# A change to a kernel

A Trainium2 kernel in raw Bass. Each change is traced through the code before it is run; then its result is given, and at the end why.

## The inputs

The reference program's inputs, by name, type and shape:

~~~text
x: float32 [8, 256, 256]
ctx_1024: float32 [8, 120, 256]
L0_xattn_Wq: float32 [256, 512]
L0_xattn_Wkv: float32 [256, 1024]
L0_xattn_null_kv: float32 [2, 64]
L0_xattn_ln_q_g: float32 [512]
L0_xattn_ln_q_b: float32 [512]
L0_xattn_ln_out_g: float32 [512]
L0_xattn_ln_out_b: float32 [512]
L0_xattn_Wout: float32 [512, 256]
L0_ffn_norm_weight: float32 [256]
L0_ffn_router_w: float32 [8, 256]
L0_ffn_router_b: float32 [8]
L0_ffn_fc1_w: float32 [8, 1024, 256]
L0_ffn_fc1_b: float32 [8, 1024]
L0_ffn_fc2_w: float32 [8, 256, 1024]
L0_ffn_fc2_b: float32 [8, 256]
~~~

## The kernel

This version passes the check below. Parts that the changes do not touch are left out, as marked.

~~~python
from contextlib import ExitStack
import concourse.bass as bass
from concourse import mybir
ALU = mybir.AluOpType
ACT = mybir.ActivationFunctionType
AX = mybir.AxisListType
F32 = mybir.dt.float32
F32R = mybir.dt.float32r
BF16 = mybir.dt.bfloat16
I32 = mybir.dt.int32
U32 = mybir.dt.uint32
P = 128
EPS = 1e-5
TOP_BIT = 30
FAR = 999.0
def steps(eng, n, stages, between=None):
    lag = max(l for l, _ in stages)
    head = lag + 2
    pairs = (n - max(0, *(-l for l, _ in stages)) - head) // 2
    def step(i):
        for l, stage in stages:
            if 0 <= i - l < n:
                stage(i - l, (i - l) % 2, (i - l) // 2)
    for i in range(head):
        step(i)
    if between:
        between()
    if pairs > 1:
        with eng.Fori(0, pairs) as j:
            for h in range(2):
                for l, stage in stages:
                    first = head + h - l
                    stage(2 * j + first, first % 2, j + first // 2)
    else:
        pairs = 0
    for i in range(head + 2 * pairs, n + lag):
        step(i)
def at_least(eng, sem, value):
    if isinstance(value, int) and value <= 0:
        return
    eng.wait_ge(sem, value)
def wait_apart(eng, sem, value, passes):
    at_least(eng, sem, value)
    if not isinstance(value, int):
        eng.sem_inc(passes)
def xattn_experts(nc, a, out, xn_dram):
    NB, NX, H = 8, 256, 256
    M = a["ctxT"].shape[-1]
    M1 = M + 1
    INNER = a["wq"].shape[-1]
    HEADS, HD = 8, INNER // 8
    C = INNER // P
    KH = H // P
    T = NB * NX
    NT = T // P
    E = a["w1T"].shape[0]
    FF = a["w1T"].shape[-1]
    FC = FF // P
    CAP = T // E
    CS = CAP // P
    ET = E * NT
    assert ET == P and CS == 2
    ctx = ExitStack()
    with ctx:
        def sb(name, shape, dt=F32):
            return ctx.enter_context(nc.sbuf_tensor(name, shape, dt))
        attention = ExitStack()
        def sba(name, shape, dt=F32):
            return attention.enter_context(nc.sbuf_tensor(name, shape, dt))
        def pb(name):
            return ctx.enter_context(nc.psum_tensor(name, [P, 512], F32))
        def sem(name):
            return ctx.enter_context(nc.semaphore(name))
        def sem2(name):
            return [sem(name + "_even"), sem(name + "_odd")]
        const = sb("const", [P, 5, P])
        ident, upper, group, before, ones = (const[:, i, :] for i in range(5))
# ... lines 78 to 99 left out
        xn = sb("xn", [P, 2, H])
        logit = sb("logit", [P, E, NT])
        lmax = sb("lmax", [P, NT])
        lsum = sb("lsum", [P, NT])
        lrec = sb("lrec", [P, NT])
        prob = sb("prob", [P, E, NT])
        probT = sb("probT", [P, P])
        hits = sb("hits", [P, 3, P], BF16)
# ... lines 108 to 118 left out
        slot = sb("slot", [P, P])
        gate = sb("gate", [P, E, NT])
        gsum = sb("gsum", [P, NT])
        grec = sb("grec", [P, NT])
        gres = sb("gres", [P, ET])
        list5 = sb("list5", [P, ET, 5], BF16)
        ghm = sb("ghm", [P, 2, CS])
        ge = sb("ge", [P, 2, CS])
        fields = sb("fields", [P, NT, 5], BF16)
        listed = sb("listed", [P, 2, CS, 5])
        idx = sb("idx", [P, 2, CS], I32)
# ... lines 130 to 176 left out
        attention.close()
        onehot = sb("onehot", [P, NT, CAP], BF16)
        xe = sb("xe", [P, 2, CS, H])
        xeT_hi = sb("xeT_hi", [P, KH, CAP], F32R)
# ... lines 181 to 186 left out
        bank = [pb(f"bank{i}") for i in range(8)]
# ... lines 188 to 226 left out
        s_xb = sem("s_xb")
        s_x1 = sem("s_x1")
        s_x1stat = sem("s_x1stat")
        s_r1 = sem("s_r1")
        s_xn = sem("s_xn")
        s_xst = sem2("s_xst")
        s_xnT = sem("s_xnT")
        s_xnTs = sem("s_xnTs")
        s_lg = sem("s_lg")
        s_logit = sem("s_logit")
        s_sm = sem("s_sm")
        s_lexp = sem("s_lexp")
# ... lines 239 to 263 left out
        s_sc = sem2("s_sc")
        s_pass_dve, s_pass_pool, s_pass_sp = sem("s_pass_dve"), sem("s_pass_pool"), sem("s_pass_sp")
        G = FC // 2
        def quarter(w, p, j):
            w = w[:] if p is None else w[:, p]
            rows, cols = w.shape[1], w.shape[2]
            if rows == KH:
                return w[:, j // 2, (j % 2) * (cols // 2):(j % 2 + 1) * (cols // 2)]
            return w[:, 2 * j:2 * j + 2, :]
        def bcast(ap, n):
            return ap.rearrange("(a n) -> a n", a=1).to_broadcast([P, n])
        PREP_BIAS = 1 + C
        PREP_GAIN = PREP_BIAS + 3 * KH + 1 + C
        PREP_DONE = PREP_GAIN + 1 + C + KH
        CONSTS = 9
        SM_PROB = 5
        ROUNDS = TOP_BIT // 2
        masks = bank[4][:, :].bitcast(BF16)
        SEL_RANKS, SEL_DONE = 2, 14
        def bit_counted(k):
            return 2 + 6 * k + 3
        BIT_MASKS = bit_counted(ROUNDS - 1) + 5
        early = ((wk[:], a["wk"]), (nullk[:], a["nullk"]), (wv[:], a["wv"]), (const[:], a["const"]))
        middle = ((wq[:], a["wq"]), (wo[:], a["wo"]), (go[:], a["go"]), (bo[:], a["bo"]), (nw[:], a["nw"]),
                  (rw[:], a["rw"]), (slots[:], bcast(a["slots"], CAP)), (tokid[:], a["tokid"]))
        late = ((gq[:], bcast(a["gq"], INNER)), (bq[:], bcast(a["bq"], INNER)), (rb[:], bcast(a["rb"], E)), (b1[:], a["b1"]),
                (b2[:].rearrange("p e h -> p (e h)"), bcast(a["b2"], E * H)),
                (more[:].rearrange("p k j -> p (k j)"), bcast(a["more"], 2 * TOP_BIT)))
        block = ctx.enter_context(nc.Block())
        @block.sync
        def _(sp):
            def ctx_load(b, p, r):
                wait_apart(sp, s_v, b - 1, s_pass_sp)
                sp.dma_start(cT[:, p], a["ctxT"][b]).then_inc(s_ctx[p], 16)
            def w_load(e, p, r):
                wait_apart(sp, s_w1l, 4 * e, s_pass_sp)
                sp.dma_start(w1[:], a["w1T"][e]).then_inc(s_w1, 16)
                wait_apart(sp, s_w2l, 4 * e, s_pass_sp)
                sp.dma_start(w2[:], a["w2T"][e]).then_inc(s_w2, 16)
            def x_load(t, p, r):
                wait_apart(sp, s_eps, 3 * (t - 1), s_pass_sp)
                wait_apart(sp, s_q, t - 1, s_pass_sp)
                sp.dma_start(xT[:, p], a["xT"][r][:, :, p * P:(p + 1) * P]).then_inc(s_x[p], 16)
                sp.dma_start(xs[:, p], a["x"][r][p * P:(p + 1) * P, :]).then_inc(s_x[p], 16)
            ctx_load(0, 0, 0)
            for dst, src in early:
                sp.dma_start(dst, src).then_inc(s_in, 16)
            for p in range(2):
                sp.dma_start(vs[M:M1, p, :], a["nullv"]).then_inc(s_null, 16)
            ctx_load(1, 1, 0)
            for dst, src in middle:
                sp.dma_start(dst, src).then_inc(s_mid, 16)
            for t in range(2):
                x_load(t, t, 0)
            for dst, src in late:
                sp.dma_start(dst, src).then_inc(s_late, 16)
            w_load(0, 0, 0)
            steps(sp, NB - 2, [(0, lambda b, p, r: ctx_load(b + 2, p, r + 1))])
            def xr_load(t, p, r):
                wait_apart(sp, s_x1, t - 1, s_pass_sp)
                sp.dma_start(xr[:, p], a["x"][r][p * P:(p + 1) * P, :]).then_inc(s_xr[p], 16)
            def x_store(t, p, r):
                sp.wait_ge(s_x1, t + 1)
                sp.dma_start(out[r][p * P:(p + 1) * P, :], x1[:, p]).then_inc(s_xst[p], 16)
                sp.wait_ge(s_xn, t + 1)
                sp.dma_start(xn_dram[r][p * P:(p + 1) * P, :], xn[:, p]).then_inc(s_xst[p], 16)
            steps(sp, NT, [(0, lambda t, p, r: None if isinstance(t, int) and t < 2 else x_load(t, p, r)),
                           (3, xr_load), (6, x_store)])
            steps(sp, E - 1, [(0, lambda e, p, r: w_load(e + 1, 1 - p, r + p))])
        @block.tensor
        def _(pe):
            K, V, TK, CKV = bank[0], bank[1], bank[2], bank[3]
            mean_q, mean_o, bias_o = bank[4], bank[5], bank[6]
            def k_and_v(b, p, r):
                pe.wait_ge(s_ctx[p], 16 * (r + 1))
                at_least(pe, s_kexp, b)
                for c in range(C):
                    for k in range(KH):
                        mm = pe.matmul(K[:, c * M:(c + 1) * M], wk[:, k, c * P:(c + 1) * P], cT[:, p, k, :],
                                       start=(k == 0), stop=(k == KH - 1))
                mm.then_inc(s_k, 1)
                at_least(pe, s_vs, b)
                for k in range(KH):
                    mm = pe.matmul(V[0:M, :], cT[:, p, k, :], wv[:, k, :], start=(k == 0), stop=(k == KH - 1))
                mm.then_inc(s_v, 1)
            def k_turn(b, p, r):
                pe.wait_ge(s_kexp, b + 1)
                at_least(pe, s_keTs, b)
                for c in range(C):
                    mm = pe.transpose(TK[0:M1, c * P:(c + 1) * P], kexp[:, p, c, :], ident)
                mm.then_inc(s_keT, 1)
            def k_times_v(b, p, r):
                pe.wait_ge(s_keTs, b + 1)
                pe.wait_ge(s_vs, b + 1)
                at_least(pe, s_kv, b)
                for c in range(C):
                    mm = pe.matmul(CKV[:, c * P:(c + 1) * P], keT[:, c * P:(c + 1) * P],
                                   vs[:, p, c * P:(c + 1) * P], start=True, stop=True)
                mm.then_inc(s_ctxkv, 1)
            def weight_means():
                pe.wait_ge(s_mid, 16 * len(middle))
                for k in range(KH):
                    mm = pe.matmul(mean_q[:, 0:INNER], ones, wq[:, k, :], start=(k == 0), stop=(k == KH - 1))
                mm.then_inc(s_mean, 1)
                pe.wait_ge(s_prep, PREP_BIAS)
                for c in range(C):
                    mm = pe.matmul(bias_o[:, 0:H], bow[:, c, :], wo[:, c, :], start=(c == 0), stop=(c == C - 1))
                mm.then_inc(s_mean, 1)
                pe.wait_ge(s_prep, PREP_GAIN)
                for c in range(C):
                    mm = pe.matmul(mean_o[:, 0:H], ones, wo[:, c, :], start=(c == 0), stop=(c == C - 1))
                mm.then_inc(s_mean, 1)
            pe.wait_ge(s_in, 16 * len(early))
            pe.wait_ge(s_null, 32)
            steps(pe, NB, [(1, k_turn), (0, k_and_v), (1, k_times_v)], weight_means)
            Q, O = bank[0:2], bank[2:4]
            TQ, TO, W, X = bank[4:8]
            def queries(t, p, r):
                pe.wait_ge(s_x[p], 32 * (r + 1))
                at_least(pe, s_u, t - 1)
                for k in range(KH):
                    mm = pe.matmul(Q[p][:, :], xT[:, p, k, :], wq[:, k, :], start=(k == 0), stop=(k == KH - 1))
                mm.then_inc(s_q, 1)
            def q_turn(t, p, r):
                pe.wait_ge(s_qe, t + 1)
                at_least(pe, s_qTs, t)
                for c in range(C):
                    mm = pe.transpose(TQ[:, c * P:(c + 1) * P], zq[:, p, c * P:(c + 1) * P], ident)
                mm.then_inc(s_qT, 1)
            def attend(t, p, r):
                pe.wait_ge(s_qTs, t + 1)
                if isinstance(t, int) and t < 2:
                    pe.wait_ge(s_kv, NB)
                at_least(pe, s_os, t - 1)
                for c in range(C):
                    mm = pe.matmul(O[p][:, c * P:(c + 1) * P], qT[:, c * P:(c + 1) * P], kv[:, r, c, :],
                                   start=True, stop=True)
                mm.then_inc(s_o, 1)
            def o_turn(t, p, r):
                pe.wait_ge(s_os, t + 1)
                at_least(pe, s_oTs, t)
                for c in range(C):
                    mm = pe.transpose(TO[:, c * P:(c + 1) * P], os_[:, p, c * P:(c + 1) * P], ident)
                mm.then_inc(s_oT, 1)
            def project(t, p, r):
                pe.wait_ge(s_oTs, t + 1)
                at_least(pe, s_x1, t)
                for c in range(C):
                    mm = pe.matmul(W[:, 0:H], oT[:, c * P:(c + 1) * P], wo[:, c, :],
                                   start=(c == 0), stop=(c == C - 1))
                mm.then_inc(s_w, 1)
            def xn_turn(t, p, r):
                pe.wait_ge(s_xn, t + 1)
                at_least(pe, s_logit, t)
                for k in range(KH):
                    mm = pe.transpose(X[:, k * P:(k + 1) * P], xn[:, p, k * P:(k + 1) * P], ident)
                mm.then_inc(s_xnT, 1)
            def route(t, p, r):
                pe.wait_ge(s_xnTs, t + 1)
                for k in range(KH):
                    mm = pe.matmul(X[:, H:H + E], xnT[:, k * P:(k + 1) * P], rw[:, k, :],
                                   start=(k == 0), stop=(k == KH - 1))
                mm.then_inc(s_lg, 1)
            pe.wait_ge(s_kexp, NB)
            pe.wait_ge(s_vs, NB)
            pe.wait_ge(s_prep, PREP_DONE)
            steps(pe, NT, [(5, xn_turn), (2, q_turn), (3, o_turn), (0, queries), (2, attend), (3, project),
                           (5, route)])
            SEL = bank[0]
            pe.wait_ge(s_sm, SM_PROB)
            pe.transpose(SEL[:, 0:P], prob[:].rearrange("p e t -> p (e t)"), ident).then_inc(s_pT, 1)
            for k in range(ROUNDS):
                pe.wait_ge(s_bit, bit_counted(k))
                pe.matmul(bank[1][:, 0:4], groupb, count[:], start=True, stop=True).then_inc(s_cnt, 1)
            pe.wait_ge(s_bit, BIT_MASKS)
            for m in range(2):
                mm = pe.transpose(masks[:, m * P:(m + 1) * P], mask[:, m, :], identb)
            mm.then_inc(s_mT, 1)
            pe.wait_ge(s_sel, SEL_RANKS)
            pe.matmul(bank[2][:, 0:P], upperb, maskT[:, 0, :], start=True, stop=False)
            pe.matmul(bank[2][:, 0:P], rowsb[:, 0, :], beforeb, start=False, stop=True).then_inc(s_rank, 1)
            pe.matmul(bank[3][:, 0:P], upperb, maskT[:, 1, :], start=True, stop=False)
            pe.matmul(bank[3][:, 0:P], rowsb[:, 1, :], beforeb, start=False, stop=False)
            pe.matmul(bank[3][:, 0:P], rowsb[:, 0, :], groupb, start=False, stop=True).then_inc(s_rank, 1)
            LIST, XE = bank[0], bank[1]
            HB, Y = bank[2:6], bank[6:8]
            def lists(e, p, r):
                pe.wait_ge(s_oh, (NT + 1) * (e + 1))
                at_least(pe, s_idx, 4 * e)
                for s in range(CS):
                    for t in range(NT):
                        mm = pe.matmul(LIST[:, 5 * s:5 * s + 5], onehot[:, t, s * P:(s + 1) * P],
                                       fields[:, t, :],
                                       start=(t == 0), stop=(t == NT - 1))
                mm.then_inc(s_il, 1)
            def xe_turn(e, p, r):
                pe.wait_ge(s_xe[p], 32 * (r + 1))
                at_least(pe, s_xes, 2 * KH * e)
                for s in range(CS):
                    for k in range(KH):
                        mm = pe.transpose(XE[:, k * CAP + s * P:k * CAP + (s + 1) * P],
                                          xe[:, p, s, k * P:(k + 1) * P], ident)
                mm.then_inc(s_xeT, 1)
            def first(e, p, r):
                pe.wait_ge(s_xes, 2 * KH * (e + 1))
                pe.wait_ge(s_w1l, 4 * (e + 1))
                for g in range(G):
                    at_least(pe, s_hm, G * e + g - 3)
                    for f in range(2 * g, 2 * g + 2):
                        into = HB[g % 4][:, (f % 2) * CAP:(f % 2 + 1) * CAP]
                        col = slice(f * P, (f + 1) * P)
                        for k in range(KH):
                            pe.matmul(into, w1_hi[:, p, k, col], xeT_lo[:, k, :], start=(k == 0), stop=False)
                            pe.matmul(into, w1_hi[:, p, k, col], xeT_hi[:, k, :], start=False, stop=False)
                            mm = pe.matmul(into, w1_lo[:, p, k, col], xeT_hi[:, k, :], start=False,
                                           stop=(k == KH - 1))
                    mm.then_inc(s_h, 1)
            def second(s, e, p):
                at_least(pe, s_yb, CS * e + s - 1)
                for f in range(FC):
                    if s == 0 and f == 0:
                        pe.wait_ge(s_w2l, 4 * (e + 1))
                    if s == 0 and f % 2 == 0:
                        pe.wait_ge(s_hml, G * e + f // 2 + 1)
                    col = slice(s * P, (s + 1) * P)
# ... lines 489 to 493 left out
            pe.wait_ge(s_sel, SEL_DONE)
            steps(pe, E, [(0, lists), (1, first), (1, lambda e, p, r: second(0, e, p)), (0, xe_turn),
                          (1, lambda e, p, r: second(1, e, p))])
        @block.vector
        def _(dve):
            K, CKV = bank[0], bank[3]
# ... lines 500 to 535 left out
            def k_max(b, p, r):
                dve.wait_ge(s_k, b + 1)
                at_least(dve, s_kexp, b - 1)
                dve.tensor_reduce(nkmax0[:, p, :], K[:, 0:C * M].rearrange("q (c m) -> q c m", c=C), AX.X,
                                  ALU.max, negate=True).then_inc(s_kneg, 1)
                dve.wait_ge(s_kneg, 3 * b + 1)
                dve.tensor_tensor(nkmax[:, p, :], nkmax0[:, p, :], nnullk[:], ALU.min).then_inc(s_kneg, 1)
                dve.wait_ge(s_kneg, 3 * b + 2)
                dve.tensor_tensor(nulld[:, p, :], nkmax[:, p, :], nullk[:], ALU.add).then_inc(s_kneg, 1)
            def kv_scale(b, p, r):
# ... lines 546 to 560 left out
                ins.then_inc(s_kv, 1)
            steps(dve, NB, [(0, k_max), (1, kv_scale)], weights)
            Q, O = bank[0:2], bank[2:4]
            W, X = bank[6:8]
            heads = "q (h d) -> q h d"
            def x_stats(t, p, r):
                dve.wait_ge(s_x[p], 32 * (r + 1))
                dve.bn_stats(statx[:, p, :], xs[:, p, :]).then_inc(s_eps, 1)
                wait_apart(dve, s_eps, 3 * t + 1, s_pass_dve)
                dve.bn_aggr(mvx[:, p, :], statx[:, p, :]).then_inc(s_eps, 1)
                dve.wait_ge(s_eps, 3 * t + 2)
                dve.tensor_scalar(epsx[:, p, :], mvx[:, p, 1:2], EPS, EPS, ALU.add, ALU.mult).then_inc(s_eps, 1)
            def q_var(t, p, r):
                dve.wait_ge(s_sq, t + 1)
                dve.wait_ge(s_eps, 3 * t + 3)
                at_least(dve, s_rq, t - 1)
                dve.scalar_tensor_tensor(out=varq[:, p, :], in0=sumsq[:, p, :], scalar=1.0 / INNER,
                                         in1=epsx[:, p, :], op0=ALU.mult, op1=ALU.add).then_inc(s_var, 1)
            def q_norm(t, p, r):
                dve.wait_ge(s_rq, t + 1)
                at_least(dve, s_qT, t - 1)
                dve.scalar_tensor_tensor(out=zq[:, p, :], in0=Q[p][:, :], scalar=rq[:, p, :], in1=gq[:],
                                         op0=ALU.mult, op1=ALU.mult).then_inc(s_u, 1)
            def q_max(t, p, r):
                dve.wait_ge(s_zb, t + 1)
                at_least(dve, s_qe, t - 1)
                dve.tensor_reduce(nqmax[:, p, :], zq[:, p, :].rearrange(heads, d=HD), AX.X, ALU.max, negate=True)\
                   .then_inc(s_qmax, 1)
            def q_rec(t, p, r):
                dve.wait_ge(s_qe, t + 1)
                dve.reciprocal(qrec[:, p, :], qsum[:, p, :]).then_inc(s_qrec, 1)
            def o_scale(t, p, r):
                dve.wait_ge(s_o, t + 1)
                dve.wait_ge(s_qrec, t + 1)
                at_least(dve, s_oT, t - 1)
                at_least(dve, s_ro, t - 1)
                dve.tensor_tensor(os_[:, p, :].rearrange(heads, d=HD), O[p][:, :].rearrange(heads, d=HD),
                                  qrec[:, p, :].unsqueeze(2).to_broadcast([P, HEADS, HD]), ALU.mult)\
                   .then_inc(s_os, 1)
                dve.wait_ge(s_os, t + 1)
                dve.bn_stats(stato[:, p, :], os_[:, p, :]).then_inc(s_ostat, 1)
                wait_apart(dve, s_ostat, 3 * t + 1, s_pass_dve)
                dve.bn_aggr(mvo[:, p, :], stato[:, p, :]).then_inc(s_ostat, 1)
                dve.wait_ge(s_ostat, 3 * t + 2)
                dve.tensor_scalar(varo[:, p, :], mvo[:, p, 1:2], EPS, None, ALU.add).then_inc(s_ostat, 1)
            def residual(t, p, r):
                dve.wait_ge(s_w, t + 1)
                dve.wait_ge(s_ro, t + 1)
                dve.wait_ge(s_xb, t + 1)
                at_least(dve, s_r1, 2 * (t - 1))
                at_least(dve, s_xn, t - 1)
                at_least(dve, s_xst[p], 32 * r)
                dve.scalar_tensor_tensor(out=x1[:, p, :], in0=W[:, 0:H], scalar=ro[:, p, :], in1=xr[:, p, :],
                                         op0=ALU.mult, op1=ALU.add).then_inc(s_x1, 1)
                dve.wait_ge(s_x1, t + 1)
                dve.bn_stats(stat1[:, p, :], x1[:, p, :]).then_inc(s_x1stat, 1)
                wait_apart(dve, s_x1stat, 3 * t + 1, s_pass_dve)
                dve.bn_aggr(mv1[:, p, :], stat1[:, p, :]).then_inc(s_x1stat, 1)
                dve.wait_ge(s_x1stat, 3 * t + 2)
                dve.tensor_scalar(var1[:, p, :], mv1[:, p, 1:2], 1.0 + EPS, EPS * EPS, ALU.mult, ALU.add)\
                   .then_inc(s_x1stat, 1)
            def take_logits(t, p, r):
                dve.wait_ge(s_lg, t + 1)
                dve.tensor_tensor(logit[:, :, t], X[:, H:H + E],
                                  rb[:], ALU.add).then_inc(s_logit, 1)
            dve.wait_ge(s_late, 16 * len(late))
            dve.wait_ge(s_prep, PREP_DONE)
            steps(dve, NT, [(1, q_norm), (4, residual), (1, q_max), (0, x_stats), (0, q_var), (2, q_rec),
                            (2, o_scale), (5, take_logits)])
            by_tile = "q e t -> q t e"
            dve.wait_ge(s_logit, NT)
            dve.tensor_reduce(lmax[:], logit[:].rearrange(by_tile), AX.X, ALU.max).then_inc(s_sm, 1)
            dve.wait_ge(s_sm, 1)
            dve.tensor_tensor(logit[:], logit[:], lmax[:].unsqueeze(1).to_broadcast([P, E, NT]), ALU.subtract)\
               .then_inc(s_sm, 1)
            dve.wait_ge(s_lexp, 1)
            dve.tensor_reduce(lsum[:], prob[:].rearrange(by_tile), AX.X, ALU.add).then_inc(s_sm, 1)
            dve.wait_ge(s_sm, 3)
            dve.reciprocal(lrec[:], lsum[:]).then_inc(s_sm, 1)
            dve.wait_ge(s_sm, 4)
            dve.tensor_tensor(prob[:], prob[:], lrec[:].unsqueeze(1).to_broadcast([P, E, NT]), ALU.mult)\
               .then_inc(s_sm, 1)
            dve.wait_ge(s_pT, 1)
            dve.tensor_copy(probT[:], bank[0][:, 0:P]).then_inc(s_bit, 1)
            dve.tensor_copy(trial[:, 0, :], more[:, 0, :]).then_inc(s_bit, 1)
            for k in range(ROUNDS):
                now, nxt = trial[:, k % 2, :], trial[:, (k + 1) % 2, :]
                dve.wait_ge(s_bit, bit_counted(k) - 3)
                with nc.allow_low_precision("counts up to 128 are exact in bfloat16"):
                    for j in range(1, 4):
                        dve.tensor_scalar(hits[:, j - 1, :], probT[:], now[:, j:j + 1].bitcast(F32), 0.0, ALU.is_ge,
                                          ALU.add, accum_out=count[:, j:j + 1]).then_inc(s_bit, 1)
                further = more[:, min(k + 1, ROUNDS - 1), :]
                dve.tensor_tensor(cand[:], now.unsqueeze(1).to_broadcast([P, 4, 4]),
                                  further.unsqueeze(2).to_broadcast([P, 4, 4]), ALU.bitwise_or).then_inc(s_bit, 1)
                dve.wait_ge(s_cnt, k + 1)
                dve.wait_ge(s_bit, bit_counted(k) + 1)
                dve.scalar_tensor_tensor(out=reached[:], in0=bank[1][:, 0:4].unsqueeze(1).to_broadcast([P, 4, 4]),
                                         scalar=CAP - 0.5, in1=cand[:].bitcast(F32), op0=ALU.is_ge, op1=ALU.mult)\
                   .then_inc(s_bit, 1)
                dve.wait_ge(s_bit, bit_counted(k) + 2)
                dve.tensor_reduce(nxt.bitcast(F32), reached[:], AX.X, ALU.max).then_inc(s_bit, 1)
            threshold = trial[:, (TOP_BIT // 2) % 2, 0:1].bitcast(F32)
            dve.wait_ge(s_bit, bit_counted(ROUNDS - 1) + 3)
            dve.tensor_scalar(mask[:, 0, :], probT[:], threshold, 0.0, ALU.is_gt, ALU.add,
                              accum_out=rows[:, 0:1]).then_inc(s_bit, 1)
            dve.tensor_scalar(mask[:, 1, :], probT[:], threshold, 0.0, ALU.is_equal, ALU.add,
                              accum_out=rows[:, 1:2]).then_inc(s_bit, 1)
            dve.wait_ge(s_bit, BIT_MASKS)
            dve.tensor_copy(rowsb[:], rows[:].unsqueeze(2).to_broadcast([P, 2, P])).then_inc(s_sel, 1)
            dve.wait_ge(s_mT, 1)
            dve.tensor_copy(maskT[:], masks[:, 0:2 * P].rearrange("q (m n) -> q m n", m=2)).then_inc(s_sel, 1)
            dve.wait_ge(s_sel, 2)
            dve.wait_ge(s_rank, 2)
            dve.scalar_tensor_tensor(out=slotg[:], in0=bank[2][:, 0:P], scalar=-FAR, in1=maskT[:, 0, :],
                                     op0=ALU.add, op1=ALU.mult).then_inc(s_sel, 1)
            dve.scalar_tensor_tensor(out=slote[:], in0=bank[3][:, 0:P], scalar=-FAR, in1=maskT[:, 1, :],
                                     op0=ALU.add, op1=ALU.mult).then_inc(s_sel, 1)
            dve.wait_ge(s_sel, 4)
            dve.scalar_tensor_tensor(out=slot[:], in0=slotg[:], scalar=FAR, in1=slote[:],
                                     op0=ALU.add, op1=ALU.add).then_inc(s_sel, 1)
            dve.wait_ge(s_sel, 5)
            def one_hots(e, tiles):
                at_least(dve, s_il, e)
                for t in tiles:
                    dve.tensor_scalar(onehot[:, t, :], slotsb[:], slot[:, bass.ds(e * NT + t, 1)], None,
                                      ALU.is_equal).then_inc(s_oh, 1)
            def take_fields(e, p, r):
                at_least(dve, s_il, e)
                dve.tensor_copy(fields[:], list5[:, bass.ds(e * NT, NT), :]).then_inc(s_oh, 1)
            flat = gate[:].rearrange("q e t -> q (e t)")
            dve.scalar_tensor_tensor(out=flat, in0=slot[:], scalar=CAP - 0.5,
# ... lines 693 to 704 left out
            dve.wait_ge(s_sel, 9)
            dve.tensor_tensor(gate[:], gate[:], grec[:].unsqueeze(1).to_broadcast([P, E, NT]), ALU.mult)\
               .then_inc(s_sel, 1)
            one_hots(0, range(8, 10))
# ... lines 709 to 719 left out
            LIST, XE, Y = bank[0], bank[1], bank[6:8]
            def take_lists(e, p, r):
                dve.wait_ge(s_il, e + 1)
                at_least(dve, s_sc[p], 32 * r)
                dve.tensor_copy(listed[:, p, :, :], LIST[:, 0:5 * CS].rearrange("q (s f) -> q s f", f=5))\
                   .then_inc(s_idx, 1)
                dve.wait_ge(s_idx, 4 * e + 1)
                dve.tensor_tensor(idx[:, p, :], listed[:, p, :, 0], listed[:, p, :, 1], ALU.add).then_inc(s_idx, 1)
                dve.tensor_tensor(ghm[:, p, :], listed[:, p, :, 2], listed[:, p, :, 3], ALU.add).then_inc(s_idx, 1)
                dve.wait_ge(s_idx, 4 * e + 3)
                dve.tensor_tensor(ge[:, p, :], ghm[:, p, :], listed[:, p, :, 4], ALU.add).then_inc(s_idx, 1)
            def split_xe(e, p, r):
                dve.wait_ge(s_xeT, e + 1)
                at_least(dve, s_h, G * e)
                for k in range(KH):
                    dve.tensor_scalar(xeT_hi[:, k, :], XE[:, k * CAP:(k + 1) * CAP], nw[:, k:k + 1], None,
                                      ALU.mult).then_inc(s_xes, 1)
                for k in range(KH):
                    dve.wait_ge(s_xes, 2 * KH * e + k + 1)
                    dve.scalar_tensor_tensor(out=xeT_lo[:, k, :], in0=XE[:, k * CAP:(k + 1) * CAP],
                                             scalar=nw[:, k:k + 1], in1=xeT_hi[:, k, :].bitcast(F32),
                                             op0=ALU.mult, op1=ALU.subtract).then_inc(s_xes, 1)
            def split_hm(e, g):
                dve.wait_ge(s_hmh, G * e + g + 1)
                dve.tensor_tensor(hm_lo[:, 2 * g:2 * g + 2, :], hm[:, 2 * g:2 * g + 2, :],
                                  hm_hi[:, 2 * g:2 * g + 2, :].bitcast(F32), ALU.subtract).then_inc(s_hml, 1)
            def w1_low(e, p, r):
                if isinstance(e, int) and e < 2:
                    return
                for j in range(4):
                    dve.wait_ge(s_w1h, 4 * e + j + 1)
                    dve.tensor_tensor(quarter(w1_lo, p, j), quarter(w1, None, j),
                                      quarter(w1_hi, p, j).bitcast(F32), ALU.subtract).then_inc(s_w1l, 1)
            def add_bias(s, e, p):
                dve.wait_ge(s_y, CS * e + s + 1)
                if s == 0:
                    at_least(dve, s_ys, CS * (e - 1))
                dve.tensor_tensor(yb[:, p, s, :], Y[s][:, 0:H], b2[:, e, :], ALU.add).then_inc(s_yb, 1)
            stages = [(0, take_lists)]
            for g in range(G):
                stages += [(1, lambda e, p, r, g=g: split_hm(e, g)),
                           (-1, lambda e, p, r, g=g: one_hots(e, range(2 * g, 2 * g + 2)))]
            stages += [(1, lambda e, p, r: add_bias(0, e, p)), (-1, lambda e, p, r: one_hots(e, range(2 * G, NT))),
                       (-1, take_fields), (0, split_xe), (1, lambda e, p, r: add_bias(1, e, p)), (-1, w1_low)]
            dve.wait_ge(s_sel, SEL_DONE)
            take_fields(0, 0, 0)
            steps(dve, E, stages)
        @block.scalar
        def _(act):
            K, V, TK = bank[0], bank[1], bank[2]
            def k_exp(b, p, r):
                act.wait_ge(s_kneg, 3 * (b + 1))
                at_least(act, s_keT, b - 1)
                at_least(act, s_ksum, 2 * (b - 1))
                for c in range(C):
                    act.activation(kexp[:, p, c, 0:M], K[:, c * M:(c + 1) * M], ACT.Exp,
                                   bias=nkmax[:, p, c:c + 1], accum_out=ksum[:, p, c:c + 1])
                act.activation(kexp[:, p, :, M], nulld[:, p, :], ACT.Exp).then_inc(s_kexp, 1)
            def v_copy(b, p, r):
                act.wait_ge(s_v, b + 1)
                at_least(act, s_ctxkv, b - 1)
                act.activation(vs[0:M, p, :], V[0:M, :], ACT.Copy).then_inc(s_vs, 1)
            def keT_copy(b, p, r):
                act.wait_ge(s_keT, b + 1)
                at_least(act, s_ctxkv, b)
                act.activation(keT[:], TK[0:M1, :], ACT.Copy).then_inc(s_keTs, 1)
            act.wait_ge(s_null, 32)
            steps(act, NB, [(1, keT_copy), (0, k_exp), (0, v_copy)])
            Q = bank[0:2]
            TQ, TO, W, X = bank[4:8]
            def q_squares(t, p, r):
                act.wait_ge(s_q, t + 1)
                at_least(act, s_var, t - 1)
                act.activation(squares[:, p, :], Q[p][:, :], ACT.Square, accum_out=sumsq[:, p, :]).then_inc(s_sq, 1)
            def q_exp(t, p, r):
                act.wait_ge(s_qmax, t + 1)
                at_least(act, s_qrec, t - 1)
                for h in range(HEADS):
                    part = zq[:, p, h * HD:(h + 1) * HD]
                    ins = act.activation(part, part, ACT.Exp, bias=nqmax[:, p, h:h + 1],
                                         accum_out=qsum[:, p, h:h + 1])
                ins.then_inc(s_qe, 1)
            def qT_copy(t, p, r):
                act.wait_ge(s_qT, t + 1)
                at_least(act, s_o, t)
                act.activation(qT[:], TQ[:, :], ACT.Copy).then_inc(s_qTs, 1)
            def oT_copy(t, p, r):
                act.wait_ge(s_oT, t + 1)
                at_least(act, s_w, t)
                act.activation(oT[:], TO[:, :], ACT.Copy).then_inc(s_oTs, 1)
            def xn_scale(t, p, r):
                act.wait_ge(s_r1, 2 * (t + 1))
                act.wait_ge(s_x1, t + 1)
                at_least(act, s_xnT, t - 1)
                at_least(act, s_xst[p], 32 * r)
                act.activation(xn[:, p, :], x1[:, p, :], ACT.Identity, bias=nm1[:, p, :], scale=r1[:, p, :]).then_inc(s_xn, 1)
            def xnT_copy(t, p, r):
                act.wait_ge(s_xnT, t + 1)
                at_least(act, s_lg, t)
                act.activation(xnT[:], X[:, 0:H], ACT.Copy).then_inc(s_xnTs, 1)
            steps(act, NT, [(5, xnT_copy), (2, qT_copy), (3, oT_copy), (4, xn_scale), (0, q_squares),
                            (1, q_exp)])
            act.wait_ge(s_sm, 2)
            act.activation(prob[:], logit[:], ACT.Exp).then_inc(s_lexp, 1)
            def w1_high(e, p, r):
                for j in range(4):
                    if j == 0:
                        act.wait_ge(s_w1, 16 * (e + 1))
                        at_least(act, s_h, G * (e - 1))
                    act.activation(quarter(w1_hi, p, j), quarter(w1, None, j), ACT.Copy).then_inc(s_w1h, 1)
            def w2_high(e, p, r):
                for j in range(4):
                    if j == 0:
                        act.wait_ge(s_w2, 16 * (e + 1))
                        at_least(act, s_y, CS * (e - 1))
                    act.activation(quarter(w2_hi, p, j), quarter(w2, None, j), ACT.Copy).then_inc(s_w2h, 1)
            for e in range(2):
                w1_high(e, e, 0)
                w2_high(e, e, 0)
            HB = bank[2:6]
            def gelu(e, g):
                act.wait_ge(s_h, G * e + g + 1)
                at_least(act, s_hml, G * (e - 1) + g + 1)
                for f in range(2 * g, 2 * g + 2):
                    ins = act.activation(hm[:, f, :], HB[g % 4][:, (f % 2) * CAP:(f % 2 + 1) * CAP], ACT.Gelu,
                                         bias=b1[:, bass.ds(e, 1), f])
                ins.then_inc(s_hm, 1)
            def hm_high(e, g):
                act.wait_ge(s_hm, G * e + g + 1)
                if g == 0:
                    at_least(act, s_y, CS * e)
                act.activation(hm_hi[:, 2 * g:2 * g + 2, :], hm[:, 2 * g:2 * g + 2, :], ACT.Copy)\
                   .then_inc(s_hmh, 1)
            def weigh(e, p, r):
                for s in range(CS):
                    act.wait_ge(s_yb, CS * e + s + 1)
                    if s == 0:
                        at_least(act, s_sc[p], 32 * r)
                    act.activation(ys[:, p, s, :], yb[:, p, s, :], ACT.Copy, scale=ge[:, p, s:s + 1])\
                       .then_inc(s_ys, 1)
            def later(split):
                return lambda e, p, r: None if isinstance(e, int) and e < 2 else split(e, p, r)
            stages = [(1, lambda e, p, r: gelu(e, 0))]
            for g in range(1, G):
                stages += [(1, lambda e, p, r, g=g: gelu(e, g)), (1, lambda e, p, r, g=g: hm_high(e, g - 1))]
            stages += [(1, lambda e, p, r: hm_high(e, G - 1)), (0, later(w2_high)), (-1, later(w1_high)), (1, weigh)]
            steps(act, E, stages)
        @block.gpsimd
        def _(pool):
            pool.memset(mhalf[:], -0.5).then_inc(s_const, 1)
            pool.memset(count[:, 0:1], float(P)).then_inc(s_const, 1)
            pool.memset(kv[:], 0.0).then_inc(s_const, 1)
            pool.wait_ge(s_in, 16 * len(early))
            for i in range(4):
                pool.tensor_copy(constb[:, i, :], const[:, i, :]).then_inc(s_const, 1)
            pool.wait_ge(s_mid, 16 * len(middle))
            pool.tensor_copy(slotsb[:], slots[:]).then_inc(s_const, 1)
            pool.tensor_copy(list5[:, :, 0:2], tokid[:]).then_inc(s_const, 1)
            def q_root(t, p, r):
                pool.wait_ge(s_var, t + 1)
                at_least(pool, s_u, t - 1)
                pool.tensor_tensor(rq[:, p, :], varq[:, p, :], mhalf[:, 0:1], ALU.pow).then_inc(s_rq, 1)
            def q_bias(t, p, r):
                pool.wait_ge(s_u, t + 1)
                pool.tensor_tensor(zq[:, p, :], zq[:, p, :], bq[:], ALU.add).then_inc(s_zb, 1)
            def o_root(t, p, r):
                pool.wait_ge(s_ostat, 3 * (t + 1))
                at_least(pool, s_x1, t - 1)
                pool.tensor_tensor(ro[:, p, :], varo[:, p, :], mhalf[:, 0:1], ALU.pow).then_inc(s_ro, 1)
            def x_bias(t, p, r):
                pool.wait_ge(s_xr[p], 16 * (r + 1))
                pool.tensor_tensor(xr[:, p, :], xr[:, p, :], bout[:], ALU.add).then_inc(s_xb, 1)
            def x1_root(t, p, r):
                pool.wait_ge(s_x1stat, 3 * (t + 1))
                at_least(pool, s_xn, t - 1)
                pool.tensor_tensor(r1[:, p, :], var1[:, p, :], mhalf[:, 0:1], ALU.pow).then_inc(s_r1, 1)
                wait_apart(pool, s_r1, 2 * t + 1, s_pass_pool)
                pool.tensor_scalar(nm1[:, p, :], mv1[:, p, 0:1], r1[:, p, :], -1.0, ALU.mult, ALU.mult)\
                    .then_inc(s_r1, 1)
            pool.wait_ge(s_late, 16 * len(late))
            pool.wait_ge(s_const, CONSTS)
            pool.wait_ge(s_prep, PREP_DONE)
            steps(pool, NT, [(1, q_bias), (4, x1_root), (3, x_bias), (0, q_root), (2, o_root)])
            xn_rows = xn_dram.rearrange("b n h -> (b n) h")
            out_rows = out.rearrange("b n h -> (b n) h")
            def gather(e, p, r):
                at_least(pool, s_xeT, e - 1)
                wait_apart(pool, s_idx, 4 * (e + 1), s_pass_pool)
                for s in range(CS):
                    pool.indirect_dma_start(
                        xe[:, p, s, :], None, xn_rows,
                        bass.IndirectOffsetOnAxis(ap=idx[:, p, s:s + 1].bitcast(U32), axis=0)).then_inc(s_xe[p], 16)
            def scatter(e, p, r):
                if p == 0:
                    at_least(pool, s_sc[1], 32 * r)
                else:
                    pool.wait_ge(s_sc[0], 32 * (r + 1))
                wait_apart(pool, s_ys, CS * (e + 1), s_pass_pool)
                for s in range(CS):
                    pool.indirect_dma_start(
                        out_rows, bass.IndirectOffsetOnAxis(ap=idx[:, p, s:s + 1].bitcast(U32), axis=0),
                        ys[:, p, s, :], None, compute_op=ALU.add).then_inc(s_sc[p], 16)
            def w1_low(e, p, j):
                pool.wait_ge(s_w1h, 4 * e + j + 1)
                pool.tensor_tensor(quarter(w1_lo, p, j), quarter(w1, None, j), quarter(w1_hi, p, j).bitcast(F32),
                                   ALU.subtract).then_inc(s_w1l, 1)
            def w2_low(e, p, r):
                for j in range(4):
                    pool.wait_ge(s_w2h, 4 * e + j + 1)
                    pool.tensor_tensor(quarter(w2_lo, p, j), quarter(w2, None, j),
                                       quarter(w2_hi, p, j).bitcast(F32), ALU.subtract).then_inc(s_w2l, 1)
            for e in range(2):
                for j in range(4):
                    w1_low(e, e, j)
                w2_low(e, e, 0)
            for p in range(2):
                pool.wait_ge(s_xst[p], 32 * (NT // 2))
            steps(pool, E, [(2, scatter), (0, gather),
                            (0, lambda e, p, r: None if isinstance(e, int) and e < 2 else w2_low(e, p, r))])
            for p in range(2):
                pool.wait_ge(s_sc[p], 32 * (E // 2))
def build(nc, args, out):
    xn_dram = nc.dram_tensor("xn_rows", (8, 256, 256), F32, kind="Internal").ap()
    xattn_experts(nc, args, out, xn_dram)
def kernel(**inputs):
    import numpy as _np
    import concourse.bacc as _bacc
    from concourse import mybir as _mybir
    from concourse.bass_utils import run_bass_kernel_spmd as _run
    i = {k: _np.asarray(v) for k, v in inputs.items()}
    part = _np.arange(128)
    tile_of, expert_of = part % 16, part // 16
    same = expert_of[:, None] == expert_of[None, :]
    const = _np.stack([_np.eye(128), part[:, None] < part[None, :], same,
                       same & (tile_of[:, None] < tile_of[None, :]), _np.full((128, 128), 1 / 256)], 1)
    tokid = _np.stack([_np.broadcast_to(part[:, None], (128, 128)),
                       _np.broadcast_to(128 * tile_of[None, :], (128, 128))], 2)
    more = _np.array([[j << (28 - 2 * k) for j in range(4)] for k in range(15)], _np.int32).reshape(-1)
    wkv = i["L0_xattn_Wkv"]
    def rows(w):
        return w.reshape(-1, 128, w.shape[-1]).transpose(1, 0, 2)
    named = {
# ... lines 962 to 967 left out
        "nullk": _np.tile(i["L0_xattn_null_kv"][0], 2)[:, None].repeat(4, 1),
        "nullv": _np.tile(i["L0_xattn_null_kv"][1], 8)[None, :],
# ... lines 970 to 988 left out
    for name, value in named.items():
        value = _np.ascontiguousarray(value)
        arrays[f"in_{name}_dram"] = value
        args[name] = nc.dram_tensor(f"in_{name}_dram", value.shape, _mybir.dt.from_np(value.dtype),
                                    kind="ExternalInput").ap()
    out = nc.dram_tensor("out_0_dram", (8, 256, 256), F32, kind="ExternalOutput").ap()
# ... lines 995 to 998 left out
~~~

## The check

Each version is built for the chip and then run in the instruction-level simulator with its race detector on. The run must end, and the outputs must be finite and agree with the reference within bounds. A version can fail by a data race, a semaphore race, a deadlock, NaN or inf, wrong values, a read of memory that it has not written, or a refusal by the build. The simulator fills memory that was never written with NaN and refuses most reads of bytes that still belong to an earlier tile.

## Change 1, to the kernel above

~~~diff
--- before.py
+++ after.py
@@ -322,13 +322,14 @@
             def xr_load(t, p, r):
                 wait_apart(sp, s_x1, t - 1, s_pass_sp)
                 sp.dma_start(xr[:, p], a["x"][r][p * P:(p + 1) * P, :]).then_inc(s_xr[p], 16)
-            def x_store(t, p, r):
+            def x1_store(t, p, r):
                 sp.wait_ge(s_x1, t + 1)
                 sp.dma_start(out[r][p * P:(p + 1) * P, :], x1[:, p]).then_inc(s_xst[p], 16)
+            def xn_store(t, p, r):
                 sp.wait_ge(s_xn, t + 1)
                 sp.dma_start(xn_dram[r][p * P:(p + 1) * P, :], xn[:, p]).then_inc(s_xst[p], 16)
             steps(sp, NT, [(0, lambda t, p, r: None if isinstance(t, int) and t < 2 else x_load(t, p, r)),
-                           (3, xr_load), (6, x_store)])
+                           (5, xr_load), (7, x1_store), (8, xn_store)])
             steps(sp, E - 1, [(0, lambda e, p, r: w_load(e + 1, 1 - p, r + p))])
         @block.tensor
         def _(pe):
@@ -414,12 +415,13 @@
                 mm.then_inc(s_w, 1)
             def xn_turn(t, p, r):
                 pe.wait_ge(s_xn, t + 1)
-                at_least(pe, s_logit, t)
+                at_least(pe, s_xnTs, t)
                 for k in range(KH):
                     mm = pe.transpose(X[:, k * P:(k + 1) * P], xn[:, p, k * P:(k + 1) * P], ident)
                 mm.then_inc(s_xnT, 1)
             def route(t, p, r):
                 pe.wait_ge(s_xnTs, t + 1)
+                at_least(pe, s_logit, t)
                 for k in range(KH):
                     mm = pe.matmul(X[:, H:H + E], xnT[:, k * P:(k + 1) * P], rw[:, k, :],
                                    start=(k == 0), stop=(k == KH - 1))
@@ -427,8 +429,8 @@
             pe.wait_ge(s_kexp, NB)
             pe.wait_ge(s_vs, NB)
             pe.wait_ge(s_prep, PREP_DONE)
-            steps(pe, NT, [(5, xn_turn), (2, q_turn), (3, o_turn), (0, queries), (2, attend), (3, project),
-                           (5, route)])
+            steps(pe, NT, [(4, o_turn), (7, xn_turn), (0, queries), (3, attend), (2, q_turn), (7, route),
+                           (4, project)])
             SEL = bank[0]
             pe.wait_ge(s_sm, SM_PROB)
             pe.transpose(SEL[:, 0:P], prob[:].rearrange("p e t -> p (e t)"), ident).then_inc(s_pT, 1)
@@ -625,8 +627,8 @@
                                   rb[:], ALU.add).then_inc(s_logit, 1)
             dve.wait_ge(s_late, 16 * len(late))
             dve.wait_ge(s_prep, PREP_DONE)
-            steps(dve, NT, [(1, q_norm), (4, residual), (1, q_max), (0, x_stats), (0, q_var), (2, q_rec),
-                            (2, o_scale), (5, take_logits)])
+            steps(dve, NT, [(1, q_norm), (5, residual), (0, x_stats), (1, q_max), (2, q_rec), (3, o_scale),
+                            (0, q_var), (7, take_logits)])
             by_tile = "q e t -> q t e"
             dve.wait_ge(s_logit, NT)
             dve.tensor_reduce(lmax[:], logit[:].rearrange(by_tile), AX.X, ALU.max).then_inc(s_sm, 1)
@@ -817,8 +819,8 @@
                 act.wait_ge(s_xnT, t + 1)
                 at_least(act, s_lg, t)
                 act.activation(xnT[:], X[:, 0:H], ACT.Copy).then_inc(s_xnTs, 1)
-            steps(act, NT, [(5, xnT_copy), (2, qT_copy), (3, oT_copy), (4, xn_scale), (0, q_squares),
-                            (1, q_exp)])
+            steps(act, NT, [(2, q_exp), (4, oT_copy), (7, xnT_copy), (0, q_squares), (6, xn_scale),
+                            (2, qT_copy)])
             act.wait_ge(s_sm, 2)
             act.activation(prob[:], logit[:], ACT.Exp).then_inc(s_lexp, 1)
             def w1_high(e, p, r):
@@ -899,7 +901,7 @@
             pool.wait_ge(s_late, 16 * len(late))
             pool.wait_ge(s_const, CONSTS)
             pool.wait_ge(s_prep, PREP_DONE)
-            steps(pool, NT, [(1, q_bias), (4, x1_root), (3, x_bias), (0, q_root), (2, o_root)])
+            steps(pool, NT, [(1, q_bias), (5, x1_root), (4, x_bias), (0, q_root), (3, o_root)])
             xn_rows = xn_dram.rearrange("b n h -> (b n) h")
             out_rows = out.rearrange("b n h -> (b n) h")
             def gather(e, p, r):
~~~

### Trace

1. The diff, hunk by hunk.
 - SP: `x_store` is split into `x1_store` (lag 7, x1 to `out`) and `xn_store` (lag 8, xn to `xn_dram`). Both increment `s_xst[p]`. `xr_load` moves from lag 3 to 5.
 - PE `xn_turn`: the wait `s_logit >= t` becomes `s_xnTs >= t`. It writes X[:, 0:256] of bank 7.
 - PE `route`: gains `at_least(pe, s_logit, t)`. It writes X[:, 256:264] of bank 7.
 - PE stage list: o_turn 4, xn_turn 7, queries 0, attend 3, q_turn 2, route 7, project 4.
 - DVE list: q_norm 1, residual 5, x_stats 0, q_max 1, q_rec 2, o_scale 3, q_var 0, take_logits 7.
 - ACT list: q_exp 2, oT_copy 4, xnT_copy 7, q_squares 0, xn_scale 6, qT_copy 2.
 - Pool list: q_bias 1, x1_root 5, x_bias 4, q_root 0, o_root 3.

2. Loop shapes. PE, DVE and ACT have lag 7, so head = 9, pairs = (16-9)//2 = 3, and the tail runs steps 15 to 22. SP has lag 8: head 10, pairs 3, tail 16 to 23. Pool has lag 5: head 7, pairs 4, tail 15 to 20. In the PE loop `first = 9 + h - 7` gives t = 2+2j and 3+2j for `xn_turn`, with p = 0, 1 and r = j+1. Those match. The integer-only tests (`t < 2`) fall inside the heads. Indexing holds.

3. Can SP and DVE block each other over the stores? `residual(t)`, at DVE step t+5, waits `at_least(dve, s_xst[p], 32 * r)`, which needs xn_store(t-2) at SP step t+6. Ahead of it in that step:
 - x_load(t+6) needs `s_q >= t+5` (queries(t+4), PE step t+4) and x_stats(t+4), DVE step t+4.
 - xr_load(t+1) needs `s_x1 >= t`.
 - x1_store(t-1) needs `s_x1 >= t`.
 None needs residual(t). With t = 2: xn_store(0) is at SP step 8, x_load(8) needs queries(6) at PE step 6, and PE reaches that after project(1) in step 5, which needs `s_x1 >= 1`. No cycle.

4. Does Pool wait on a later `xr_load`? x_bias(t) is at Pool step t+4 and xr_load(t) at SP step t+5. The latter needs queries(t+3), x_stats(t+3) and `s_x1 >= t-1`. Those lie in PE and DVE steps up to t+3. They use q_root(t+2) and x_bias(t-2), both at Pool step t+2. The wait can be met.

5. The rest of the cross-engine order at a middle step, i = 10.
 - PE o_turn(6) needs o_scale(6), DVE step 9.
 - xn_turn(3) needs xn_scale(3), ACT step 9.
 - queries(10) needs q_norm(8), DVE step 9.
 - attend(7) needs qT_copy(7), ACT step 9, fed by q_turn(7), PE step 9.
 - q_turn(8) needs q_exp(8), first in ACT step 10, fed by q_max(8), DVE step 9.
 - route(3) needs xnT_copy(3), third in ACT step 10. Before it there, oT_copy(6) needs o_turn(6), first in PE step 10.
 - project(6) needs `s_x1 >= 6`, which is residual(5), DVE step 10. That needs project(5), PE step 9.
 - q_var(10), late in DVE step 10, needs q_squares(10), which needs queries(10).
 - q_root(10) follows q_var(10), and q_norm(10) follows at DVE step 11.
 No back edge appears.

6. Does splitting the stores spoil `s_xst`? Parity 0 receives x1(0), xn(0), x1(2), xn(2) in turn. x1_store(t) issues only after `s_x1 >= t+1`, and residual(t) has already waited for the full 32r. An early increment of the next pair cannot fill an older wait. Pool's final wait of 32*8 = 256 per parity still covers all 32 stores.

7. Two-deep buffers.
 - xr[p]: reloaded after `s_x1 >= t-1`, so residual(t-2) has read it.
 - xn[p]: rewritten after `s_xnT >= t-1` and `s_xst`.
 - mv1 and var1: guarded by `s_r1 >= 2*(t-1)`; r1 and nm1 by `s_xn >= t-1`.
 - os_ and varo: guarded by `s_oT >= t-1` and `s_ro >= t-1`; ro by `s_x1 >= t-1`.
 - sumsq: guarded by `s_var`; qsum by `s_qrec`; nqmax by `s_qe`.
 - qrec[p]: q_rec(t+2) follows o_scale(t), whose completion DVE observed through `dve.wait_ge(s_os, t + 1)`.
 All of these close.

8. Bank 7 by bytes. xn_turn(t+1) overwrites columns 0:256, last read by xnT_copy(t); `s_xnTs >= t+1` covers that. route(t+1) overwrites columns 256:264, last read by take_logits(t); `s_logit >= t+1` covers that. Byte for byte, the waits suffice.

9. Bank 7 by bank. Is take_logits(t), reading `X[:, H:H + E]`, ordered with xn_turn(t+1), writing `X[:, k * P:(k + 1) * P]`? Formerly `at_least(pe, s_logit, t)` in `xn_turn` did it. What PE has waited for by xn_turn(t+1), at PE step t+8:
 - `s_xn >= t+2` goes back to residual(t+1), DVE step t+6.
 - project(t+3) in the step before needs residual(t+2), DVE step t+7, second in the list.
 - o_turn(t+4), directly before, needs o_scale(t+4), DVE step t+7, sixth in the list.
 - take_logits(t) is the eighth and last of DVE step t+7.
 Every edge ends ahead of it. With t = 0, xn_turn(1) may begin after o_scale(4), while take_logits(0) still follows q_var(7). At the end, xn_turn(15) has even fewer waits ahead of it, as o_turn(18) does not exist. The pair is unordered on every trip.

10. A second unordered pair: xnT_copy(t+1) on ACT waits `s_xnT >= t+2` and `s_lg >= t+1`, neither of which includes take_logits(t). ACT and DVE may read bank 7 together.

11. Does that matter? The Trainium skill's PSUM page says that two different engines in one bank and quadrant at once raise a collision even at disjoint columns, reads against reads included, and that guarding must be by bank rather than by address. All these accesses span 128 partitions, so all quadrants are shared. The transposes also clear written bits over the whole bank, but the finished logit data stay, so that part is harmless to take_logits. The printed passing code orders the other shared banks as wholes: HB by `s_hm`, XE by `s_xes`, W by `s_x1`.

12. Weighing. No deadlock, stale buffer or semaphore ambiguity was found; arithmetic is unchanged. The one fault is the lost order on bank 7, unordered on every schedule, though whether it is reported depends on the detector judging by bank rather than bytes. If it judges only bytes, step 8 closes the change and it passes. The forecast is a PSUM bank conflict between xn_turn(t+1) and take_logits(t).

Verdict before the run: it fails with a data race (chance of passing: 38 in 100).

### Result

The version failed with a data race.

~~~text
PsumBankConflict: PSUM bank conflict (core 0): DVE READ(bank7) and the earlier PE WRITE(bank7) both use PSUM bank 7, partitions 0-31, and nothing orders them: the earlier instruction is PE instruction #256 and engine DVE is only synchronized with PE instructions through #246.
Prior Instruction I-692 :  PE Matmult out=[dt.float32@bank7_set+128:[[512, 128], [1, 128]]] in=[dt.float32@const_set:[[640, 128], [1, 128]], dt.float32@xn_set+384:[[512, 128], [1, 128]]] start_tensor_calc=True stop_tensor_calc=True is_transpose=True tile_size=(128, 128) tile_position=(0, 0)  update:S[s_xnT]++1
Current Instruction I-2423 : DVE TensorTensor wait:S[s_lg]>=1 out=[dt.float32@logit_set:[[128, 128], [16, 8]]] in=[dt.float32@bank7_set+256:[[512, 128], [1, 8]], dt.float32@rb_set:[[8, 128], [1, 8]]] op=AluOpType.add  update:S[s_logit]++1
~~~

## Trying a fix

Step 9 found it. I-692, PE #256, writing bank7+128 from xn+384, is `xn_turn(1)` at k = 1. I-2423, waiting `s_lg` >= 1, is `take_logits(0)`. DVE is synchronized only through PE #246. Restoring `s_logit` in `xn_turn` also orders step 10's pair.

~~~diff
--- before.py
+++ after.py
@@ -416,5 +416,5 @@
             def xn_turn(t, p, r):
                 pe.wait_ge(s_xn, t + 1)
-                at_least(pe, s_xnTs, t)
+                at_least(pe, s_logit, t)
                 for k in range(KH):
                     mm = pe.transpose(X[:, k * P:(k + 1) * P], xn[:, p, k * P:(k + 1) * P], ident)
~~~

`take_logits(t-1)` follows `route(t-1)`, hence `xnT_copy(t-1)`, so `s_logit` covers both readers before `xn_turn(t)`. Its new demand at PE step t+7 reaches DVE step t+6, whose last needs are `q_squares(t+6)` and `route(t-1)`, both from PE step t+6: no cycle. The wait in `route` becomes redundant. Other banks are guarded whole. A hidden fault in the new lags is the remaining risk. Chance of passing: 90 in 100.

The patched version passed the check.

The run confirms that one wait on `s_logit` in `xn_turn` closes the fault; the patched version was not run on a chip. It cures it: the logits are read before the next transposes start. The split stores and new lags stay. The wait kept in `route` is redundant. In the forecast, "both from PE step t+6" is inexact: `q_squares(t+6)` is ACT step t+6, fed by `queries(t+6)` on PE.

## Why change 1 failed

The rule that decides is in the message and in the Trainium skill's PSUM page: two engines in one bank and quadrant must be ordered even at disjoint columns, because colliding reads return wrong data. Before the change, `at_least(pe, s_logit, t)` ahead of the transposes kept bank 7 whole. On a chip the results could be wrong whenever the accesses overlap (not run).

The trace in hindsight. The forecast of a failure was right, by the real cause. Step 9 decided it and holds. Recounted: head 9 and pairs 3 for lag 7; SP head 10 and pairs 3; Pool head 7 and pairs 4; 32*8 = 256 per parity. The result settles the doubt of step 12: for two different engines in one PSUM bank, the check judges by bank and partitions, not bytes. The second pair, in step 10, was not reported; the patched version orders it through `s_logit`, then `s_xnT`. The finding rested on no left-out line.

To carry over. When a wait that guards a PSUM tensor is narrowed to the columns each instruction uses, list every engine that still touches the same bank and quadrant, and require an ordering for each pair even where the columns are disjoint.
